# A change to a kernel

A Trainium2 kernel in raw Bass. Each change is traced through the code before it is run; then its result is given, and at the end why.

## The inputs

From the reference program:

~~~python
kernel_name = 'mk_adj_ffn_d1_adj_r2_6966b3'
~~~

The reference program's inputs, by name, type and shape:

~~~text
x: float32 [32, 256, 256]
adj: float32 [32, 256, 256]
L0_gnn_W1: float32 [256, 256]
L0_gnn_b1: float32 [256]
L0_gnn_W2: float32 [256, 256]
L0_gnn_b2: float32 [256]
L0_gnn_W3: float32 [256, 256]
L0_gnn_b3: float32 [256]
L0_ffn_W_hash: float32 [4, 256]
L0_ffn_W1: float32 [64, 256, 1024]
L0_ffn_b1: float32 [64, 1024]
L0_ffn_W2: float32 [64, 1024, 256]
L0_ffn_b2: float32 [64, 256]
~~~

## The kernel

This version passes the check below. Parts that the changes do not touch are left out, as marked.

~~~python
import concourse.bass as bass
from concourse import mybir
from contextlib import ExitStack
def gnn_then_hash_routed_experts(
    nc: bass.Bass,
    x: bass.AP,
    adj: bass.AP,
    gw1: bass.AP,
    gb1: bass.AP,
    gw2: bass.AP,
    gb2: bass.AP,
    gw3: bass.AP,
# ... lines 13 to 19 left out
):
# ... lines 21 to 23 left out
    i32 = mybir.dt.int32
    ALU = mybir.AluOpType
    ACT = mybir.ActivationFunctionType
    AX = mybir.AxisListType
    P = 128
    B, N, D = x.shape
    E, _, F = ew1.shape
    K = 2
    T = B * N
    CAP = -(-(T * K * 5) // (E * 4))
    EPS = 1e-5
    BUCKET_SCALE = 8.0
    PAIRS = B // 2
    TPP = 2 * N // P
    KD = D // P
    NT = T // P
    JF = F // P
    WIDTHS = [128, 192, 256, CAP]
    PLAIN = 192
    HIDDEN_RING = 4
    FILL = P
# ... lines 45 to 65 stand in the diff
            return ctx.enter_context(nc.sbuf_tensor(name, shape, dt))
        def sem(name):
            return ctx.enter_context(nc.semaphore(name))
        ident = sb("ident", [P, P])
# ... lines 70 to 76 stand in the diff
            ones_f = sb1("ones_f", [P, P])
# ... lines 78 to 84 stand in the diff
            gw3_sb = sb1("gw3_sb", [P, KD, D])
            gb1_sb = sb1("gb1_sb", [P, KD])
            gb2_sb = sb1("gb2_sb", [P, KD])
# ... lines 88 to 98 stand in the diff
            s2 = sb1("s2", [P, 2, KD, D])
# ... lines 100 to 108 stand in the diff
            floor_i = sb1("floor_i", [P, 3, K * TPP], i32)
            floor_f = sb1("floor_f", [P, 3, K * TPP])
            bucket = sb1("bucket", [P, K * TPP])
            same = sb1("same", [P, TPP])
            onehot = sb1("onehot", [P, K, TPP, E], bf16)
# ... lines 114 to 123 stand in the diff
        w1_lo = sb("w1_lo", [P, KD, F], fp32r)
        h_hi = sb("h_hi", [P, JF, CAP], fp32r)
        h_lo = sb("h_lo", [P, JF, CAP], fp32r)
        hid = sb("hid", [P, HIDDEN_RING, CAP])
# ... lines 128 to 140 stand in the diff
        COUNTS = ps[:, 7, 0:E]
        XT_BANKS, H_BANK, H_BANKS, Y_BANK2 = ps[:, 0:2, :], 2, 4, 6
        def bank(b, g):
            return ps[:, 4 * g + b, :].rearrange("p (k n) -> p k n", k=2)
        def y_bank(c, m):
            return ps[0:m, Y_BANK2 + c // 2, (c % 2) * D:(c % 2) * D + D]
        S = {n: sem(n) for n in """
# ... lines 148 to 156 stand in the diff
        w1_loaded = [sem(f"w1_loaded{s}") for s in range(2)]
# ... lines 158 to 164 stand in the diff
            return 2 * j + u // 2 + HALF * (u % 2)
        def later(j, u, d):
            return j + (u + d) // U, (u + d) % U
        def uses(j, u):
            return 2 * j + u // 2 + 1
        def rounds_sent(eng, j, u, d):
            at, place = later(j, u, d)
            eng.wait_ge(y_sent[place], SENT * (at + 1))
# ... lines 173 to 197 left out
        def passed(eng):
            eng.sem_inc(S["passed"], 1)
        def is_first(i):
            return isinstance(i, int) and i == 0
        def is_last(i, n):
            return isinstance(i, int) and i == n - 1
        @block.sync
        def _(sp):
            def load_x(i):
                sp.dma_start(x_in[:, :, :], x_tok[bass.ds(i * 2 * N, 2 * N), :].rearrange(
                    "(t p) d -> p t d", p=P)).then_inc(S["x_loaded"], 16)
# ... lines 209 to 217 stand in the diff
            def load_w2(j, u, h):
                sp.dma_start(w2_half[:, h, :, :], ew2[expert(j, u), h * F // 2:(h + 1) * F // 2, :].rearrange(
                    "(f p) d -> p f d", p=P)).then_inc(w2_loaded[h], 16)
            def load_b2(j, u):
                sp.dma_start(eb2_bc[:, u % 2, :], eb2[expert(j, u), :].partition_broadcast(
# ... lines 223 to 226 left out
            with nc.allow_non_contiguous_dma(reason="256 bias values, once"):
                sp.dma_start(gb1_sb[:, :], gb1.rearrange("(k p) -> p k", p=P)).then_inc(S["consts_in"], 16)
                sp.dma_start(gb2_sb[:, :], gb2.rearrange("(k p) -> p k", p=P)).then_inc(S["consts_in"], 16)
            sp.dma_start(gw2_sb[:, :, :], gw2.rearrange("(k p) d -> p k d", p=P)).then_inc(S["consts_in"], 16)
            sp.dma_start(gw3_sb[:, :, :], gw3.rearrange("(k p) d -> p k d", p=P)).then_inc(S["consts_in"], 16)
            sp.dma_start(gb3_bc[:, :], gb3.partition_broadcast(P)).then_inc(S["consts_in"], 16)
            for k in range(K):
# ... lines 234 to 246 stand in the diff
                load_b2(0, u)
            def fill(j, u, n):
                sp.dma_start(rows_hbm[bass.ds(expert(j, u) * STRIDE + n, FILL), :],
                             empty_row[:, :]).then_inc(filled[u], 16)
            def load_rows(j, u, n):
# ... lines 252 to 254 left out
                def body(w):
# ... lines 256 to 259 left out
                    if rest:
                        sp.dma_start(xr[0:rest, u, full, :], rows_hbm[bass.ds(
                            row + full * P, rest), :]).then_inc(xr_loaded[u], 16 if full else 32)
                by_width(sp, n, body)
            sp.wait_ge(S["count_made"], 1)
            passed(sp)
# ... lines 266 to 271 stand in the diff
            def round_of_loads(j):
                n = first_counts if is_first(j) else counts_of(sp, mybir.EngineType.SP, j, 2)
                for u in range(U):
                    i = U * j + u
                    if not (is_last(j, E // U) and u >= 2):
                        fill(*later(j, u, 2), n[u + 2])
                    if not (is_first(j) and u < 2):
                        sp.wait_ge(S["hid_ps"], JF * (i - 1))
# ... lines 280 to 288 left out
                            load_w2(j, u, h)
                    if not (is_first(j) and u < 2):
                        sp.wait_ge(S["y_made"], i - 1)
                        load_b2(j, u)
# ... lines 293 to 305 stand in the diff
            nc.gpsimd.memset(ones_f[:, :], 1.0)
# ... lines 307 to 334 stand in the diff
                                        ALU.add).then_inc(S["pool_step"], 1)
                pool.wait_ge(S["pool_step"], 2 * i + 2)
                nc.gpsimd.tensor_tensor(run_cnt[:, :], run_cnt[:, :], two_cnt[:, 0, :], ALU.add).then_inc(S["pool_step"], 1)
                pool.wait_ge(S["pool_step"], 2 * i + 3)
# ... lines 339 to 344 stand in the diff
                    for t in range(TPP):
                        c = k * TPP + t
                        nc.gpsimd.indirect_dma_start(
# ... lines 348 to 384 stand in the diff
                with pool.If(n > PLAIN):
                    for q in range(4):
                        pool.wait_ge(S["w1_hi"], 2 * i + q // 2 + 1)
                        cols = slice(q * F // 4, (q + 1) * F // 4)
                        nc.gpsimd.tensor_tensor(w1_lo[:, :, cols], w1_sb[:, u % 2, :, cols],
                                                w1_hi[:, :, cols].bitcast(fp32), ALU.subtract).then_inc(S["w1_lo"], 1)
                with pool.Else():
                    pool.wait_ge(S["w1_hi"], 2 * i + 2)
                    passed(pool)
                    for q in range(4):
                        pool.drain().then_inc(S["w1_lo"], 1)
                pool.wait_ge(S["w2_hi"], 2 * i + 2)
                nc.gpsimd.tensor_tensor(w2_low[:, u % 2, JF // 2:, :], w2_half[:, 1, :, :],
                                        w2_hi[:, u % 2, JF // 2:, :].bitcast(fp32), ALU.subtract).then_inc(w2_lo[1], 1)
# ... lines 399 to 408 left out
        def _(act):
            act.wait_ge(S["consts_in"], 16 * N_CONSTS)
            def out_of_psum(to, frm, ready, done, g_no):
                act.wait_ge(ready, g_no + 1)
                nc.scalar.copy(to, frm).then_inc(done, 1)
            def relu_out(to, g, b, bias, ready, done, g_no):
                act.wait_ge(ready, g_no + 1)
                for hb in range(KD):
                    last = nc.scalar.activation(to[:, g, hb, :], bank(b, g)[:, hb, :], ACT.Relu,
                                                bias=bias[:, hb:hb + 1])
# ... lines 419 to 424 stand in the diff
                        act.wait_ge(S["o3_ps"], 2 * (i - 1) + g + 1)
                    out_of_psum(adj_t[:, g, :, :], bank(T_BANK, g), S["adj_t_ps"], S["adj_t_sb"], 2 * i + g)
                for g in range(2):
                    out_of_psum(y_t[:, g, :, :], bank(Y_BANK, g), S["y_ps"], S["y_sb"], 2 * i + g)
                for g in range(2):
                    relu_out(h1_t, g, H1_BANK, gb1_sb, S["h1_ps"], S["h1_sb"], 2 * i + g)
                for g in range(2):
# ... lines 432 to 440 stand in the diff
            def w2_hi_parts(j, u):
                i = U * j + u
                if not (is_first(j) and u < 2):
                    act.wait_ge(S["down_done"], i - 1)
                for h in range(2):
                    act.wait_ge(w2_loaded[h], 16 * (i + 1))
                    nc.scalar.copy(w2_hi[:, u % 2, h * JF // 2:(h + 1) * JF // 2, :],
                                   w2_half[:, h, :, :]).then_inc(S["w2_hi"], 1)
            w2_hi_parts(0, 0)
            def round_of_gelus(j):
                n = counts_of(act, mybir.EngineType.Activation, j, 0)
                for u in range(U):
                    i = U * j + u
                    bias = bass.ds(expert(j, u), 1)
                    def body(w):
                        for f in range(JF):
                            if f == 0 and w > PLAIN and not (is_first(j) and u == 0):
                                act.wait_ge(S["down_done"], i)
                            act.wait_ge(S["hid_ps"], JF * i + f + 1)
                            if not (is_first(j) and u == 0 and f < HIDDEN_RING):
                                act.wait_ge(S["hid_lo"], JF // 2 * i + (f - HIDDEN_RING) // 2 + 1)
                            h_ps = ps[:, H_BANK + f % H_BANKS, 0:w]
                            last = nc.scalar.activation(hid[:, f % HIDDEN_RING, 0:w], h_ps, ACT.Gelu,
                                                        bias=eb1_t[:, f, bias])
                            if w > PLAIN:
                                last = nc.scalar.activation(h_hi[:, f, 0:w], h_ps, ACT.Gelu, bias=eb1_t[:, f, bias])
                            last.then_inc(S["gelu_done"], 1)
                    by_width(act, n[u], body)
# ... lines 469 to 532 stand in the diff
                        last = nc.vector.tensor_tensor_reduce(
                            out=prod[:, c, :], in0=payload[:, 0, t, 0:D], in1=hash_bc[:, k, :], scale=1.0,
                            scalar=0.0, op0=ALU.mult, op1=ALU.add, accum_out=score[:, c:c + 1])
                step(last)
                step(nc.vector.tensor_scalar(floor_i[:, 0, :], score[:, :], BUCKET_SCALE, None, ALU.mult))
                step(nc.vector.tensor_copy(floor_f[:, 0, :], floor_i[:, 0, :]))
# ... lines 539 to 549 left out
                if not is_first(i):
                    dve.wait_ge(S["run_made"], i)
                nc.vector.tensor_tensor(tile_cnt[:, :, :], onehot[:, 0, :, :], onehot[:, 1, :, :],
                                        ALU.add).then_inc(S["cnt_made"], 1)
            def slots(i):
                dve.wait_ge(S["prefix_ps"], i + 1)
# ... lines 556 to 582 stand in the diff
                    assert made["n"] - at == PER_PAIR, (made["n"] - at, PER_PAIR)
                    made["base"], made["n"] = 0, made["n"] + (PAIRS - 3) * PER_PAIR
            pairs(dve, pair_of_graphs)
            slots(PAIRS - 1)
            dve.wait_ge(S["total_ps"], 1)
            nc.vector.tensor_scalar(count[:, :].rearrange("p (a h) -> p h a", h=2),
                                    COUNTS.rearrange("p (h a) -> p h a", h=2), float(CAP), None,
                                    ALU.min).then_inc(S["count_made"], 1)
            dve.wait_ge(S["count_made"], 1)
            passed(dve)
            def hidden_parts(j, u, n):
                i = U * j + u
                def body(w):
                    for g in range(JF // 2):
                        fs = slice(2 * g, 2 * g + 2)
                        ring = hid[:, 2 * g % HIDDEN_RING:2 * g % HIDDEN_RING + 2, 0:w]
                        if g == 0 and w <= PLAIN and not (is_first(j) and u == 0):
                            dve.wait_ge(S["down_done"], i)
                        dve.wait_ge(S["gelu_done"], JF * i + 2 * g + 2)
                        if w <= PLAIN:
                            nc.vector.tensor_copy(h_hi[:, fs, 0:w], ring).then_inc(S["hid_hi"], 1)
                        else:
                            dve.sem_inc(S["hid_hi"], 1)
                        dve.wait_ge(S["hid_hi"], JF // 2 * i + g + 1)
                        nc.vector.tensor_tensor(h_lo[:, fs, 0:w], ring, h_hi[:, fs, 0:w].bitcast(fp32),
                                                ALU.subtract).then_inc(S["hid_lo"], 1)
                by_width(dve, n, body)
            def next_operands(j, u, n):
                i = U * j + u
                def body(w):
                    if w > PLAIN:
                        dve.wait_ge(w1_loaded[u % 2], 16 * uses(j, u))
                        for h in range(2):
                            cols = slice(h * F // 2, (h + 1) * F // 2)
                            nc.vector.tensor_copy(w1_hi[:, :, cols], w1_sb[:, u % 2, :, cols]).then_inc(S["w1_hi"], 1)
                    else:
                        for h in range(2):
                            dve.drain().then_inc(S["w1_hi"], 1)
                    if not (is_first(j) and u < 2):
                        dve.wait_ge(S["hid_ps"], JF * (i - 1))
                    dve.wait_ge(S["xt_ps"], i + 1)
                    if w > PLAIN:
                        nc.vector.tensor_copy(xt_hi[:, u % 2, :, 0:w], XT_BANKS[:, :, 0:w]).then_inc(S["xt_hi"], 1)
                        dve.wait_ge(S["xt_hi"], i + 1)
                        nc.vector.tensor_tensor(xt_lo[:, u % 2, :, 0:w], XT_BANKS[:, :, 0:w],
                                                xt_hi[:, u % 2, :, 0:w].bitcast(fp32),
                                                ALU.subtract).then_inc(S["xt_sb"], 1)
                    else:
                        for k, done in enumerate((S["xt_hi"], S["xt_sb"])):
                            nc.vector.tensor_copy(xt[:, u % 2, k, 0:w], XT_BANKS[:, k, 0:w]).then_inc(done, 1)
                by_width(dve, n, body)
            def w2_lo_half(j, u):
                dve.wait_ge(S["w2_hi"], 2 * (U * j + u) + 1)
                nc.vector.tensor_tensor(w2_low[:, u % 2, 0:JF // 2, :], w2_half[:, 0, :, :],
# ... lines 637 to 657 stand in the diff
            def round_of_results(j):
                n = first_counts if is_first(j) else counts_of(dve, mybir.EngineType.DVE, j, 1)
                for u in range(U):
                    hidden_parts(j, u, n[u])
                    if not (is_last(j, E // U) and u == 3):
                        next_operands(*later(j, u, 1), n[u + 1])
# ... lines 664 to 680 stand in the diff
            pe.wait_ge(S["consts_in"], 16 * N_CONSTS)
            pe.wait_ge(S["eb1_loaded"], 16)
            def product(to, lhs, rhs, done):
                for b in range(KD):
                    for k in range(KD):
                        last = nc.tensor.matmul(to[:, b, :], lhs(k, b), rhs(k), start=(k == 0), stop=(k == KD - 1))
                last.then_inc(done, 1)
            def half(b):
                return slice(b * P, b * P + P)
            for f in range(JF):
                last = nc.tensor.transpose(ps[:, 3, f * E:f * E + E], eb1_in[:, f * P:f * P + P], ident[0:E, 0:E])
            last.then_inc(S["b1_ps"], 1)
            def prefix(i):
                pe.wait_ge(S["cnt_made"], i + 1)
                if not is_first(i):
                    pe.wait_ge(S["run_made"], i)
# ... lines 697 to 702 left out
                nc.tensor.matmul(PREFIX, ones_b[:, :], run_cnt[:, :].unsqueeze(1).to_broadcast([P, TPP, E]),
                                 start=False, stop=True).then_inc(S["prefix_ps"], 1)
            def pair_of_graphs(i):
                for g in range(2):
                    if g == 0:
                        pe.wait_ge(S["adj_loaded"], 16 * (i + 1))
                    for mb in range(KD):
                        for nb in range(KD):
                            last = nc.tensor.transpose(bank(T_BANK, g)[:, mb, half(nb)],
                                                       adj_in[:, 2 * g + nb, half(mb)], ident[:, :])
                    last.then_inc(S["adj_t_ps"], 1)
                for g in range(2):
                    pe.wait_ge(S["xn_made"], i + 1)
# ... lines 716 to 718 left out
                for g in range(2):
                    pe.wait_ge(S["y_sb"], 2 * i + g + 1)
                    if not is_first(i):
                        pe.wait_ge(S["x1_made"], 2 * (i - 1) + g + 1)
                    product(bank(H1_BANK, g), lambda k, b: gw1_sb[:, k, half(b)],
                            lambda k: y_t[:, g, k, :], S["h1_ps"])
                for g in range(2):
                    pe.wait_ge(S["h1_sb"], 2 * i + g + 1)
                    if is_first(i):
                        pe.wait_ge(S["b1_sb"], 1)
                    elif g == 0:
                        pe.wait_ge(S["prefix_read"], i)
# ... lines 731 to 748 left out
            pe.wait_ge(S["run_made"], PAIRS)
            nc.tensor.matmul(COUNTS, ones_b[:, :], run_cnt[:, :], start=True, stop=True).then_inc(S["total_ps"], 1)
            pe.wait_ge(S["count_made"], 1)
            passed(pe)
            def rows_in(j, u):
                pe.wait_ge(xr_loaded[u], 32 * (j + 1))
                if not (is_first(j) and u == 0):
                    pe.wait_ge(S["xt_sb"], U * j + u)
                for c, m in blocks(CAP):
                    for k in range(KD):
                        last = nc.tensor.transpose(XT_BANKS[:, k, c * P:c * P + m], xr[0:m, u, c, half(k)],
                                                   ident[0:m, 0:m])
                last.then_inc(S["xt_ps"], 1)
            def up(j, u, w):
                i = U * j + u
                pe.wait_ge(w1_loaded[u % 2], 16 * uses(j, u))
                pe.wait_ge(S["xt_sb"], i + 1)
                for f in range(JF):
                    if w > PLAIN:
                        pe.wait_ge(S["w1_lo"], 4 * i + f // 2 + 1)
                    if not (is_first(j) and u == 0 and f < H_BANKS):
                        pe.wait_ge(S["gelu_done"], JF * i + f + 1 - H_BANKS)
# ... lines 771 to 776 left out
                    for at, (lhs, rhs) in enumerate(parts):
                        last = nc.tensor.matmul(to, lhs, rhs, start=(at == 0), stop=(at == len(parts) - 1))
                    last.then_inc(S["hid_ps"], 1)
            def down(j, u, w):
                i = U * j + u
                if not (is_first(j) and u == 0):
                    pe.wait_ge(S["y_made"], i)
                for c, m in blocks(w):
                    for f in range(JF):
                        if c == 0 and f % (JF // 2) == 0:
                            pe.wait_ge(w2_lo[f // (JF // 2)], i + 1)
                        if c == 0 and f % 2 == 0:
                            pe.wait_ge(S["hid_lo"], JF // 2 * i + f // 2 + 1)
                        for at, (hp, wp) in enumerate(((h_hi, w2_hi), (h_hi, w2_low), (h_lo, w2_hi))):
                            last = nc.tensor.matmul(y_bank(c, m), hp[:, f, c * P:c * P + m],
                                                    wp[:, u % 2, f, :], start=(f == 0 and at == 0),
                                                    stop=(f == JF - 1 and at == 2))
                last.then_inc(S["down_done"], 1)
            rows_in(0, 0)
            def round_of_products(j):
                n = counts_of(pe, mybir.EngineType.PE, j, 0)
                for u in range(U):
                    def body(w):
                        up(j, u, w)
                        if not (is_last(j, E // U) and u == 3):
                            rows_in(*later(j, u, 1))
                        down(j, u, w)
                    by_width(pe, n[u], body)
# ... lines 805 to 811 stand in the diff
    from concourse import mybir as _mybir
    from concourse.bass_utils import run_bass_kernel_spmd as _run
    nc = _bacc.Bacc("TRN2", target_bir_lowering=False, num_devices=1)
    arrays, args = {}, []
    for name in _INS:
        a = _np.ascontiguousarray(inputs[name])
        arrays[f"in_{name}_dram"] = a
        args.append(nc.dram_tensor(f"in_{name}_dram", a.shape, _mybir.dt.from_np(a.dtype), kind="ExternalInput").ap())
    for i, (shape, dtype) in enumerate(_OUTS):
        dt = _mybir.dt.from_np(_np.dtype(dtype))
        args.append(nc.dram_tensor(f"out_{i}_dram", shape, dt, kind="ExternalOutput").ap())
# ... lines 823 to 826 stand in the diff
~~~

## The check

Each version is built for the chip and then run in the instruction-level simulator with its race detector on. The run must end, and the outputs must be finite and agree with the reference within bounds. A version can fail by a data race, a semaphore race, a deadlock, NaN or inf, wrong values, a read of memory that it has not written, or a refusal by the build. The simulator fills memory that was never written with NaN and refuses most reads of bytes that still belong to an earlier tile. The race detector takes semaphore waits and drains, with what follows from them, as order. Queue order serves between TensorE's matmuls and transposes, except in the row-tile case below; on another engine it does not order a compute instruction's write after an earlier compute instruction's read, whatever the distance. It also counts as data races, when nothing orders them, two engines on one PSUM bank and 32-partition quadrant, reads included; two matmuls from different row tiles of one tiling mode into one bank and quadrant; and two Pool instructions in which different Q7 cores both read or both write the same 16 partitions, the cores being counted from each operand's start partition. A wait on an engine's compute instruction covers its earlier compute instructions. Most reads of SBUF or PSUM bytes last written under another tensor's name are refused, padding included.

## Change 1, to the kernel above

~~~diff
--- before.py
+++ after.py
@@ -45,21 +45,16 @@
     STRIDE = CAP + FILL
     CB = -(-CAP // P)
     ROW = D + 4
-    NONE = float(1 << 20)
+    ID, WEIGHT = D, D + 1
+    DROPPED = float(1 << 20)
     U = 4
     HALF = E // 2
-    LOADED = 16
-    SENT = 48
-    G = KD * F // (K * D)
-    LAST = NT // G
-    ZROWS = 8
+    SENT = 16 * CB
     def blocks(w):
         return [(c, min(P, w - c * P)) for c in range(-(-w // P))]
     rows_hbm = nc.dram_tensor("expert_rows", (E * STRIDE, ROW), fp32, kind="Internal").ap()
-    pairs_hbm = nc.dram_tensor("pair_results", (T * K, D), fp32, kind="Internal").ap()
     x_tok = x.rearrange("b n d -> (b n) d")
     adj_tok = adj.rearrange("b n m -> (b n) m")
-    out_tok = out.rearrange("b n d -> (b n) d")
     ctx = ExitStack()
     with ctx:
         def sb(name, shape, dt=fp32):
@@ -70,7 +65,7 @@
         eb1_t = sb("eb1_t", [P, JF, E])
         empty_row = sb("empty_row", [FILL, ROW])
         count = sb("count", [P, E], i32)
-        x1 = sb("x1", [P, NT, D])
+        lane = sb("lane", [P, 1])
         with ExitStack() as first:
             def sb1(name, shape, dt=fp32):
                 return first.enter_context(nc.sbuf_tensor(name, shape, dt))
@@ -78,7 +73,7 @@
             ones_b = sb1("ones_b", [P, P], bf16)
             before = sb1("before", [P, P], bf16)
             expert_no = sb1("expert_no", [P, E])
-            pair_id = sb1("pair_id", [P, PAIRS, K, TPP], i32)
+            token_no = sb1("token_no", [P, PAIRS, TPP])
             minus_half = sb1("minus_half", [P, TPP])
             gw1_sb = sb1("gw1_sb", [P, KD, D])
             gw2_sb = sb1("gw2_sb", [P, KD, D])
@@ -88,11 +83,11 @@
             gb3_bc = sb1("gb3_bc", [P, D])
             hash_bc = sb1("hash_bc", [P, K, D])
             eb1_in = sb1("eb1_in", [E, F])
-            zeros_t = sb1("zeros", [P, ZROWS * D])
             x_in = sb1("x_in", [P, TPP, D])
             adj_in = sb1("adj_in", [P, TPP, N])
             xn = sb1("xn", [P, TPP, D])
-            xb3_t = sb1("xb3", [P, TPP, D])
+            xb3 = sb1("xb3", [P, TPP, D])
+            x1 = sb1("x1", [P, TPP, D])
             adj_t = sb1("adj_t", [P, 2, KD, N])
             y_t = sb1("y_t", [P, 2, KD, N])
             h1_t = sb1("h1_t", [P, 2, KD, N])
@@ -100,9 +95,10 @@
             h2_t = sb1("h2_t", [P, 2, KD, N])
             s3 = sb1("s3", [P, 2, KD, D])
             stats = sb1("stats", [P, TPP, 6])
-            mv = sb1("mv", [P, TPP, 2])
-            var_e = sb1("var_e", [P, TPP])
-            rstd = sb1("rstd", [P, 4, TPP])
+            mv = sb1("mv", [P, 2, TPP, 2])
+            var_e = sb1("var_e", [P, 2, TPP])
+            rstd = sb1("rstd", [P, 2, 4, TPP])
+            shift = sb1("shift", [P, TPP])
             payload = sb1("payload", [P, K, TPP, ROW])
             prod = sb1("prod", [P, K * TPP, D])
             score = sb1("score", [P, K * TPP])
@@ -114,10 +110,10 @@
             tile_cnt = sb1("tile_cnt", [P, TPP, E], bf16)
             two_cnt = sb1("two_cnt", [P, 2, E], bf16)
             run_cnt = sb1("run_cnt", [P, E], bf16)
-            picked_t = sb1("picked", [P, K * TPP * E])
+            picked = sb1("picked", [P, K * TPP * E])
             pos = sb1("pos", [P, 3, K * TPP])
+            both = sb1("both", [P, 2, TPP])
             slot = sb1("slot", [P, K * TPP], i32)
-        zeros, xb3, picked = zeros_t[:, :], xb3_t[:, :, :], picked_t[:, :]
         w2_hi = sb("w2_hi", [P, 2, JF, D], fp32r)
         w2_low = sb("w2_low", [P, 2, JF, D], fp32r)
         w1_hi = sb("w1_hi", [P, KD, F], fp32r)
@@ -128,13 +124,14 @@
         xt_hi = sb("xt_hi", [P, 2, KD, CAP], fp32r)
         xt_lo = sb("xt_lo", [P, 2, KD, CAP], fp32r)
         xt = sb("xt", [P, 2, KD, CAP])
+        y_sum = sb("y_sum", [P, CB, D])
         y_out = sb("y_out", [P, 2, CB, D])
+        row_no = sb("row_no", [P, 2, CB])
+        row_i = sb("row_i", [P, U, CB], i32)
         xr = sb("xr", [P, U, CB, ROW])
         eb2_bc = sb("eb2_bc", [P, 2, D])
         w2_half = sb("w2_half", [P, 2, JF // 2, D])
         w1_sb = sb("w1_sb", [P, 2, KD, F])
-        pr_in = w1_sb[:, :, :, :].rearrange("p s k (t d) -> p s (k t) d", d=2 * D).rearrange(
-            "p s t (k d) -> p s t k d", k=K)
         ps = ctx.enter_context(nc.psum_tensor("ps", [P, 8, 512], fp32))
         T_BANK, Y_BANK, H1_BANK, S2_BANK, H2_BANK, S3_BANK, O3_BANK = 0, 1, 2, 3, 0, 1, 2
         PREFIX = ps[:, 3, 0:TPP * E]
@@ -148,9 +145,9 @@
             adj_loaded x_loaded consts_in eb1_loaded consts_made
             adj_t_ps y_ps h1_ps s2_ps h2_ps s3_ps o3_ps
             adj_t_sb y_sb h1_sb s2_sb h2_sb s3_sb x1_made
-            xn_made xb3_made x_free var_made rough_made cnt_made prefix_ps prefix_read run_made
-            slots_made rows_sent pairs_zeroed total_ps count_made b1_ps b1_sb dve_step pool_step
-            xt_ps xt_sb hid_ps gelu_done hid_hi hid_lo down_done xt_hi w1_hi w1_lo w2_hi y_made summed stored passed""".split()}
+            xn_made xb3_made scale_made var_made rough_made cnt_made prefix_ps prefix_read run_made
+            slots_made rows_made rows_copied rows_sent x1_stored spare_zeroed rows_known y_summed total_ps count_made b1_ps b1_sb dve_step pool_step
+            xt_ps xt_sb hid_ps gelu_done hid_hi hid_lo down_done xt_hi w1_hi w1_lo w2_hi y_made passed""".split()}
         y_sent = [sem(f"y_sent{u}") for u in range(U)]
         filled = [sem(f"filled{u}") for u in range(U)]
         xr_loaded = [sem(f"xr_loaded{u}") for u in range(U)]
@@ -158,7 +155,6 @@
         w2_loaded = [sem(f"w2_loaded{h}") for h in range(2)]
         w2_lo = [sem(f"w2_lo{h}") for h in range(2)]
         b2_loaded = [sem(f"b2_loaded{s}") for s in range(2)]
-        pr_loaded = [sem(f"pr_loaded{s}") for s in range(2)]
         N_CONSTS = 8
         block = ctx.enter_context(nc.Block())
         def expert(j, u):
@@ -209,9 +205,10 @@
             def load_adj(i):
                 sp.dma_start(adj_in[:, :, :], adj_tok[bass.ds(i * 2 * N, 2 * N), :].rearrange(
                     "(t p) d -> p t d", p=P)).then_inc(S["adj_loaded"], 16)
-            def zero_pairs(i):
-                sp.dma_start(pairs_hbm[bass.ds(i * P * ZROWS, P * ZROWS), :].rearrange(
-                    "(p r) d -> p (r d)", p=P), zeros).then_inc(S["pairs_zeroed"], 16)
+            def store_x1(i):
+                sp.wait_ge(S["x1_made"], 2 * i + 2)
+                sp.dma_start(out[bass.ds(i * 2 * N, 2 * N), :].rearrange("(t p) d -> p t d", p=P),
+                             x1[:, :, :]).then_inc(S["x1_stored"], 16)
             def load_w1(j, u):
                 sp.dma_start(w1_sb[:, u % 2, :, :], ew1[expert(j, u)].rearrange(
                     "(k p) f -> p k f", p=P)).then_inc(w1_loaded[u % 2], 16)
@@ -234,13 +231,15 @@
                 sp.dma_start(hash_bc[:, k, :], w_hash[k, :].partition_broadcast(P)).then_inc(S["consts_in"], 16)
             sp.dma_start(eb1_in[:, :], eb1).then_inc(S["eb1_loaded"], 16)
             sp.wait_ge(S["consts_made"], 1)
+            sp.dma_start(out[T:T + P, :], xr[:, 0, 0, 0:D]).then_inc(S["spare_zeroed"], 16)
             with sp.Fori(1, PAIRS) as i:
                 sp.wait_ge(S["adj_t_ps"], 2 * i)
                 load_adj(i)
-                sp.wait_ge(S["x_free"], 2 * i)
+                sp.wait_ge(S["xn_made"], i)
+                sp.wait_ge(S["xb3_made"], i)
                 load_x(i)
-                zero_pairs(i - 1)
-            zero_pairs(PAIRS - 1)
+                store_x1(i - 1)
+            store_x1(PAIRS - 1)
             for u in range(2):
                 load_w1(0, u)
                 load_w2(0, 0, u)
@@ -266,6 +265,7 @@
             first_counts = counts_of(sp, mybir.EngineType.SP, 0, 2)
             fill(0, 0, first_counts[0])
             fill(0, 1, first_counts[1])
+            sp.wait_ge(S["spare_zeroed"], 16)
             sp.wait_ge(S["rows_sent"], 16 * K * NT)
             passed(sp)
             load_rows(0, 0, first_counts[0])
@@ -293,13 +293,6 @@
             rounds(sp, round_of_loads)
             for u in range(U):
                 sp.wait_ge(y_sent[u], SENT * (E // U))
-            pair_rows = pairs_hbm.rearrange("(t k) d -> t (k d)", k=K)
-            with sp.Fori(0, LAST // 2) as q:
-                for s in range(2):
-                    sp.wait_ge(S["summed"], 2 * q + s + 1)
-                    sp.dma_start(pr_in[:, s, :, :, :].rearrange("p t k d -> p t (k d)"),
-                                 pair_rows[bass.ds((2 * q + s) * G * P, G * P), :].rearrange(
-                                     "(t p) d -> p t d", p=P)).then_inc(pr_loaded[s], 16)
         @block.gpsimd
         def _(pool):
             nc.gpsimd.memset(xr[:, :, :, :], 0.0)
@@ -307,28 +300,28 @@
             nc.gpsimd.memset(ones_b[:, :], 1.0)
             nc.gpsimd.memset(run_cnt[:, :], 0.0)
             nc.gpsimd.memset(minus_half[:, :], -0.5)
-            nc.gpsimd.memset(zeros, 0.0)
             nc.gpsimd.memset(payload[:, :, :, :], 0.0)
             nc.gpsimd.memset(empty_row[:, :], 0.0).then_inc(S["pool_step"], 1)
             pool.wait_ge(S["pool_step"], 1)
-            nc.gpsimd.memset(empty_row[:, D:D + 1].bitcast(i32), T * K)
+            nc.gpsimd.memset(empty_row[:, ID:ID + 1], float(T))
             nc.gpsimd.affine_select(out=ident[:, :], in_=ones_f[:, :], compare_op=ALU.is_equal, fill=0.0, base=0,
                                     pattern=[[-1, P]], channel_multiplier=1)
             nc.gpsimd.affine_select(out=before[:, :], in_=ones_b[:, :], compare_op=ALU.is_gt, fill=0.0, base=0,
                                     pattern=[[1, P]], channel_multiplier=-1)
             nc.gpsimd.iota(expert_no[:, :], pattern=[[1, E]], base=0, channel_multiplier=0,
                            allow_small_or_imprecise_dtypes=True)
-            nc.gpsimd.iota(pair_id[:, :, :, :], pattern=[[TPP * P * K, PAIRS], [1, K], [P * K, TPP]], base=0,
-                           channel_multiplier=K).then_inc(S["consts_made"], 1)
+            nc.gpsimd.iota(lane[:, :], pattern=[[1, 1]], base=0, channel_multiplier=1,
+                           allow_small_or_imprecise_dtypes=True)
+            nc.gpsimd.iota(token_no[:, :, :], pattern=[[TPP * P, PAIRS], [P, TPP]], base=0, channel_multiplier=1,
+                           allow_small_or_imprecise_dtypes=True).then_inc(S["consts_made"], 1)
             pool.wait_ge(S["consts_in"], 16 * N_CONSTS)
             def add_b3(i):
                 pool.wait_ge(S["x_loaded"], 16 * (i + 1))
                 if not is_first(i):
                     pool.wait_ge(S["x1_made"], 2 * i)
-                nc.gpsimd.tensor_tensor(xb3, x_in[:, :, :], gb3_bc[:, :].unsqueeze(1).to_broadcast([P, TPP, D]),
+                nc.gpsimd.tensor_tensor(xb3[:, :, :], x_in[:, :, :],
+                                        gb3_bc[:, :].unsqueeze(1).to_broadcast([P, TPP, D]),
                                         ALU.add).then_inc(S["xb3_made"], 1)
-                pool.wait_ge(S["xb3_made"], i + 1)
-                pool.sem_inc(S["x_free"], 1)
             def count_pair(i):
                 pool.wait_ge(S["prefix_ps"], i + 1)
                 nc.gpsimd.tensor_tensor(two_cnt[:, :, :], tile_cnt[:, 0:2, :], tile_cnt[:, 2:4, :],
@@ -339,6 +332,7 @@
                 nc.gpsimd.tensor_tensor(run_cnt[:, :], run_cnt[:, :], two_cnt[:, 1, :], ALU.add).then_inc(S["run_made"], 1)
                 pool.wait_ge(S["run_made"], i + 1)
             def send_rows(i):
+                pool.wait_ge(S["rows_copied"], i + 1)
                 pool.wait_ge(S["slots_made"], i + 1)
                 passed(pool)
                 for k in range(K):
@@ -348,37 +342,40 @@
                             out=rows_hbm, out_offset=bass.IndirectOffsetOnAxis(ap=slot[:, c:c + 1], axis=0),
                             in_=payload[:, k, t, :], in_offset=None, bounds_check=E * STRIDE - 1,
                             oob_is_err=False).then_inc(S["rows_sent"], 16)
-            def rough_rstd(n):
+            def rough_rstd(which, n):
                 pool.wait_ge(S["var_made"], n)
-                nc.gpsimd.tensor_tensor(rstd[:, 0, :], var_e[:, :], minus_half[:, :], ALU.pow).then_inc(
-                    S["rough_made"], 1)
-            rough_rstd(1)
+                nc.gpsimd.tensor_tensor(rstd[:, which, 0, :], var_e[:, which, :], minus_half[:, :],
+                                        ALU.pow).then_inc(S["rough_made"], 1)
+            rough_rstd(0, 1)
             def pair_of_graphs(i):
+                if not is_first(i):
+                    rough_rstd(1, 2 * i + 1)
                 add_b3(i)
+                if not is_last(i, PAIRS):
+                    rough_rstd(0, 2 * i + 2)
                 if not is_first(i):
                     count_pair(i - 1)
-                if not is_last(i, PAIRS):
-                    rough_rstd(2 * i + 2)
-                if not is_first(i):
                     send_rows(i - 1)
-                rough_rstd(2 * i + 3 if not is_last(i, PAIRS) else 2 * PAIRS)
             pairs(pool, pair_of_graphs)
+            rough_rstd(1, 2 * PAIRS)
             count_pair(PAIRS - 1)
             send_rows(PAIRS - 1)
-            pool.wait_ge(S["pairs_zeroed"], 16 * PAIRS)
+            pool.wait_ge(S["x1_stored"], 16 * PAIRS)
+            pool.wait_ge(S["spare_zeroed"], 16)
             pool.wait_ge(S["count_made"], 1)
             passed(pool)
             def send_results(j, u, n):
                 def body(w):
+                    if not (is_first(j) and u == 0):
+                        rounds_sent(pool, j, u, -1)
                     pool.wait_ge(S["y_made"], U * j + u + 1)
                     passed(pool)
                     cs = blocks(w)
                     for c, m in cs:
                         nc.gpsimd.indirect_dma_start(
-                            out=pairs_hbm, out_offset=bass.IndirectOffsetOnAxis(
-                                ap=xr[0:m, u, c, D:D + 1].bitcast(i32), axis=0),
-                            in_=y_out[0:m, u % 2, c, :], in_offset=None, bounds_check=T * K - 1,
-                            oob_is_err=False).then_inc(y_sent[u], SENT - 16 * (len(cs) - 1) if c == 0 else 16)
+                            out=out, out_offset=bass.IndirectOffsetOnAxis(ap=row_i[0:m, u, c:c + 1], axis=0),
+                            in_=y_out[0:m, u % 2, c, :], in_offset=None, bounds_check=T + P - 1,
+                            compute_op=ALU.add).then_inc(y_sent[u], SENT - 16 * (len(cs) - 1) if c == 0 else 16)
                 by_width(pool, n, body)
             def lo_parts(j, u, n):
                 i = U * j + u
@@ -419,6 +416,13 @@
                 last.then_inc(done, 1)
             act.wait_ge(S["b1_ps"], 1)
             nc.scalar.copy(eb1_t[:, :, :].rearrange("p f e -> p (f e)"), ps[:, 3, :]).then_inc(S["b1_sb"], 1)
+            def normalise(i):
+                act.wait_ge(S["scale_made"], i + 1)
+                for t in range(TPP):
+                    last = nc.scalar.activation(xn[:, t, :], x_in[:, t, :], ACT.Identity,
+                                                scale=rstd[:, 0, 3, t:t + 1], bias=shift[:, t:t + 1])
+                last.then_inc(S["xn_made"], 1)
+            normalise(0)
             def pair_of_graphs(i):
                 for g in range(2):
                     if not is_first(i):
@@ -432,9 +436,16 @@
                     out_of_psum(s2[:, g, :, :], bank(S2_BANK, g), S["s2_ps"], S["s2_sb"], 2 * i + g)
                 for g in range(2):
                     relu_out(h2_t, g, H2_BANK, gb2_sb, S["h2_ps"], S["h2_sb"], 2 * i + g)
+                if not is_first(i):
+                    act.wait_ge(S["rows_made"], i)
+                    nc.scalar.copy(payload[:, 1, :, 0:D], payload[:, 0, :, 0:D]).then_inc(S["rows_copied"], 1)
                 for g in range(2):
                     out_of_psum(s3[:, g, :, :], bank(S3_BANK, g), S["s3_ps"], S["s3_sb"], 2 * i + g)
+                if not is_last(i, PAIRS):
+                    normalise(i + 1)
             pairs(act, pair_of_graphs)
+            act.wait_ge(S["rows_made"], PAIRS)
+            nc.scalar.copy(payload[:, 1, :, 0:D], payload[:, 0, :, 0:D]).then_inc(S["rows_copied"], 1)
             act.wait_ge(S["count_made"], 1)
             act.wait_ge(S["b1_sb"], 1)
             passed(act)
@@ -469,64 +480,61 @@
                     if not (is_last(j, E // U) and u == 3):
                         w2_hi_parts(*later(j, u, 1))
             rounds(act, round_of_gelus)
-            with act.Fori(0, LAST) as q:
-                act.wait_ge(S["summed"], q + 3)
-                act.dma_start(out_tok[bass.ds(q * G * P, G * P), :].rearrange("(t p) d -> p t d", p=P),
-                              x1[:, bass.ds(q * G, G), :]).then_inc(S["stored"], 16)
-            act.wait_ge(S["stored"], 16 * LAST)
         @block.vector
         def _(dve):
-            PER_PAIR = 6 + 17 + 3
+            PER_PAIR = 6 + 4 + 16
             made = {"base": 0, "n": 0}
             def step(ins):
                 made["n"] += 1
                 ins.then_inc(S["dve_step"], 1)
                 dve.wait_ge(S["dve_step"], made["base"] + made["n"])
-            def norm_scale(src, n_norm):
+            def variances(which, src):
                 for t in range(TPP):
                     last = nc.vector.bn_stats(stats[:, t, :], src(t))
                 step(last)
                 passed(dve)
                 for t in range(TPP):
-                    last = nc.vector.bn_aggr(mv[:, t, :], stats[:, t, :])
+                    last = nc.vector.bn_aggr(mv[:, which, t, :], stats[:, t, :])
                 step(last)
-                nc.vector.tensor_scalar(var_e[:, :], mv[:, :, 1], EPS, None, ALU.add).then_inc(S["var_made"], 1)
+                nc.vector.tensor_scalar(var_e[:, which, :], mv[:, which, :, 1], EPS, None,
+                                        ALU.add).then_inc(S["var_made"], 1)
+            def scales(which, n_norm):
+                r = rstd[:, which, :, :]
                 dve.wait_ge(S["rough_made"], n_norm)
-                step(nc.vector.tensor_tensor(rstd[:, 1, :], rstd[:, 0, :], rstd[:, 0, :], ALU.mult))
-                step(nc.vector.tensor_tensor(rstd[:, 2, :], rstd[:, 1, :], var_e[:, :], ALU.mult))
-                step(nc.vector.tensor_scalar(rstd[:, 1, :], rstd[:, 2, :], -0.5, 1.5, ALU.mult, ALU.add))
-                step(nc.vector.tensor_tensor(rstd[:, 3, :], rstd[:, 0, :], rstd[:, 1, :], ALU.mult))
-            def first_norm(i, n_norm):
+                step(nc.vector.tensor_tensor(r[:, 1, :], r[:, 0, :], r[:, 0, :], ALU.mult))
+                step(nc.vector.tensor_tensor(r[:, 2, :], r[:, 1, :], var_e[:, which, :], ALU.mult))
+                step(nc.vector.tensor_scalar(r[:, 1, :], r[:, 2, :], -0.5, 1.5, ALU.mult, ALU.add))
+                step(nc.vector.tensor_tensor(r[:, 3, :], r[:, 0, :], r[:, 1, :], ALU.mult))
+            def first_variances(i):
                 dve.wait_ge(S["x_loaded"], 16 * (i + 1))
-                norm_scale(lambda t: x_in[:, t, :], n_norm)
-                if not is_first(i):
-                    dve.wait_ge(S["y_ps"], 2 * i)
-                for t in range(TPP):
-                    last = nc.vector.tensor_scalar(xn[:, t, :], x_in[:, t, :], mv[:, t, 0:1], rstd[:, 3, t:t + 1],
-                                                   ALU.subtract, ALU.mult)
-                last.then_inc(S["xn_made"], 1)
-                dve.wait_ge(S["xn_made"], i + 1)
-                dve.sem_inc(S["x_free"], 1)
+                if not is_first(i):
+                    dve.wait_ge(S["xn_made"], i)
+                variances(0, lambda t: x_in[:, t, :])
+            def first_scales(i, n_norm):
+                scales(0, n_norm)
+                nc.vector.scalar_tensor_tensor(out=shift[:, :], in0=mv[:, 0, :, 0], scalar=-1.0,
+                                               in1=rstd[:, 0, 3, :], op0=ALU.mult,
+                                               op1=ALU.mult).then_inc(S["scale_made"], 1)
             def residual(i):
                 dve.wait_ge(S["xb3_made"], i + 1)
+                if not is_first(i):
+                    dve.wait_ge(S["x1_stored"], 16 * i)
                 for g in range(2):
                     dve.wait_ge(S["o3_ps"], 2 * i + g + 1)
-                    nc.vector.tensor_tensor(x1[:, bass.ds(TPP * i + 2 * g, 2), :], bank(O3_BANK, g),
+                    nc.vector.tensor_tensor(x1[:, 2 * g:2 * g + 2, :], bank(O3_BANK, g),
                                             xb3[:, 2 * g:2 * g + 2, :], ALU.add).then_inc(S["x1_made"], 1)
                 dve.wait_ge(S["x1_made"], 2 * i + 2)
                 passed(dve)
             def second_norm(i):
-                norm_scale(lambda t: x1[:, bass.ds(TPP * i + t, 1), :], 2 * i + 3 if not is_last(i, PAIRS)
-                           else 2 * PAIRS)
+                variances(1, lambda t: x1[:, t, :])
+                scales(1, 2 * i + 3 if not is_last(i, PAIRS) else 2 * PAIRS)
                 if not is_first(i):
                     dve.wait_ge(S["rows_sent"], 16 * K * TPP * i)
-                nc.vector.tensor_copy(payload[:, :, :, D:D + 1].rearrange("p k t o -> p k (t o)").bitcast(i32),
-                                      pair_id[:, bass.ds(i, 1), :, :].rearrange("p o k t -> p (o k) t"))
                 for t in range(TPP):
-                    last = nc.vector.tensor_scalar(payload[:, 0, t, 0:D], x1[:, bass.ds(TPP * i + t, 1), :],
-                                                   mv[:, t, 0:1], rstd[:, 3, t:t + 1], ALU.subtract, ALU.mult)
-                step(last)
-                nc.vector.tensor_copy(payload[:, 1, :, 0:D], payload[:, 0, :, 0:D])
+                    last = nc.vector.tensor_scalar(payload[:, 0, t, 0:D], x1[:, t, :], mv[:, 1, t, 0:1],
+                                                   rstd[:, 1, 3, t:t + 1], ALU.subtract, ALU.mult)
+                last.then_inc(S["rows_made"], 1)
+                dve.wait_ge(S["rows_made"], i + 1)
                 for k in range(K):
                     for t in range(TPP):
                         c = k * TPP + t
@@ -556,27 +564,38 @@
                 if not is_first(i):
                     dve.wait_ge(S["rows_sent"], 16 * K * TPP * i)
                 nc.vector.tensor_tensor(
-                    picked.rearrange("p (k c) -> p k c", k=K),
+                    picked[:, :].rearrange("p (k c) -> p k c", k=K),
                     onehot[:, :, :, :].rearrange("p k t e -> p k (t e)"),
                     PREFIX.unsqueeze(1).to_broadcast([P, K, TPP * E]), ALU.mult).then_inc(S["prefix_read"], 1)
                 dve.wait_ge(S["prefix_read"], i + 2)
-                step(nc.vector.tensor_reduce(pos[:, 0, :], picked.rearrange("p (c e) -> p c e", e=E), AX.X, ALU.add))
+                step(nc.vector.tensor_reduce(pos[:, 0, :], picked[:, :].rearrange("p (c e) -> p c e", e=E), AX.X, ALU.add))
                 step(nc.vector.tensor_tensor(pos[:, 0, TPP:2 * TPP], pos[:, 0, TPP:2 * TPP], same[:, :], ALU.add))
                 nc.vector.scalar_tensor_tensor(out=pos[:, 1, :], in0=bucket[:, :], scalar=float(STRIDE),
                                                in1=pos[:, 0, :], op0=ALU.mult, op1=ALU.add)
-                step(nc.vector.tensor_scalar(pos[:, 2, :], pos[:, 0, :], float(CAP), NONE, ALU.is_ge, ALU.mult))
-                nc.vector.tensor_tensor(slot[:, :], pos[:, 1, :], pos[:, 2, :], ALU.add).then_inc(S["slots_made"], 1)
+                nc.vector.tensor_scalar(pos[:, 2, :], pos[:, 0, :], float(CAP), DROPPED, ALU.is_ge, ALU.mult)
+                step(nc.vector.scalar_tensor_tensor(out=both[:, 0, :], in0=pos[:, 0, TPP:2 * TPP], scalar=float(CAP),
+                                                    in1=same[:, :], op0=ALU.is_lt, op1=ALU.mult))
+                nc.vector.tensor_scalar(both[:, 1, :], same[:, :], float(T), None, ALU.mult)
+                number = token_no[:, bass.ds(i, 1), :].rearrange("p o t -> p (o t)")
+                nc.vector.tensor_scalar(payload[:, 0, :, WEIGHT], both[:, 0, :], 1.0 / K, 1.0 / K, ALU.mult, ALU.add)
+                nc.vector.tensor_copy(payload[:, 0, :, ID], number)
+                step(nc.vector.tensor_tensor(slot[:, :], pos[:, 1, :], pos[:, 2, :], ALU.add))
+                nc.vector.tensor_tensor(payload[:, 1, :, ID], both[:, 1, :], number,
+                                        ALU.max).then_inc(S["slots_made"], 1)
                 dve.wait_ge(S["slots_made"], i + 1)
             dve.sem_inc(S["prefix_read"], 1)
-            first_norm(0, 1)
+            first_variances(0)
+            first_scales(0, 1)
             def pair_of_graphs(i):
                 at = made["n"]
                 if not isinstance(i, int):
                     made["base"] = (i - 1) * PER_PAIR
+                if not is_last(i, PAIRS):
+                    first_variances(i + 1)
                 if not is_first(i):
                     slots(i - 1)
                 if not is_last(i, PAIRS):
-                    first_norm(i + 1, 2 * i + 2)
+                    first_scales(i + 1, 2 * i + 2)
                 residual(i)
                 second_norm(i)
                 if not isinstance(i, int):
@@ -637,21 +656,36 @@
                                         w2_hi[:, u % 2, 0:JF // 2, :].bitcast(fp32), ALU.subtract).then_inc(w2_lo[0], 1)
             def results_out(j, u, n):
                 i = U * j + u
+                ids = xr[:, u, :, ID:ID + 1].rearrange("p c o -> p (c o)")
+                dve.wait_ge(S["xt_ps"], i + 1)
+                nc.vector.tensor_scalar(row_no[:, u % 2, :], ids, float(T), lane[:, 0:1], ALU.is_ge,
+                                        ALU.mult).then_inc(S["rows_known"], 1)
+                if not (is_first(j) and u < 2):
+                    rounds_sent(dve, j, u, -2)
+                dve.wait_ge(S["rows_known"], i + 1)
+                nc.vector.tensor_tensor(row_i[:, u, :], row_no[:, u % 2, :], ids, ALU.add)
+                def weigh(c, m):
+                    return nc.vector.tensor_scalar(y_out[0:m, u % 2, c, :], y_sum[0:m, c, :],
+                                                   xr[0:m, u, c, WEIGHT:WEIGHT + 1], None, ALU.mult)
                 def waits():
                     dve.wait_ge(b2_loaded[u % 2], 16 * uses(j, u))
-                    if not (is_first(j) and u < 2):
-                        rounds_sent(dve, j, u, -2)
                     dve.wait_ge(S["down_done"], i + 1)
                 with dve.If(n < P + 1):
                     waits()
-                    nc.vector.tensor_tensor(y_out[:, u % 2, 0, :], y_bank(0, P), eb2_bc[:, u % 2, :],
-                                            ALU.add).then_inc(S["y_made"], 1)
+                    nc.vector.tensor_tensor(y_sum[:, 0, :], y_bank(0, P), eb2_bc[:, u % 2, :],
+                                            ALU.add).then_inc(S["y_summed"], 1)
+                    dve.wait_ge(S["y_summed"], i + 1)
+                    weigh(0, P).then_inc(S["y_made"], 1)
                 with dve.Else():
                     waits()
-                    nc.vector.tensor_tensor(y_out[:, u % 2, 0:2, :], ps[:, Y_BANK2, :].rearrange("p (c d) -> p c d", c=2),
+                    nc.vector.tensor_tensor(y_sum[:, 0:2, :], ps[:, Y_BANK2, :].rearrange("p (c d) -> p c d", c=2),
                                             eb2_bc[:, u % 2, :].unsqueeze(1).to_broadcast([P, 2, D]), ALU.add)
-                    nc.vector.tensor_tensor(y_out[0:CAP - 2 * P, u % 2, 2, :], y_bank(2, CAP - 2 * P),
-                                            eb2_bc[0:CAP - 2 * P, u % 2, :], ALU.add).then_inc(S["y_made"], 1)
+                    nc.vector.tensor_tensor(y_sum[0:CAP - 2 * P, 2, :], y_bank(2, CAP - 2 * P),
+                                            eb2_bc[0:CAP - 2 * P, u % 2, :], ALU.add).then_inc(S["y_summed"], 1)
+                    dve.wait_ge(S["y_summed"], i + 1)
+                    for c, m in blocks(CAP):
+                        last = weigh(c, m)
+                    last.then_inc(S["y_made"], 1)
             first_counts = counts_of(dve, mybir.EngineType.DVE, 0, 1)
             next_operands(0, 0, first_counts[0])
             w2_lo_half(0, 0)
@@ -664,17 +698,6 @@
                         w2_lo_half(*later(j, u, 1))
                     results_out(j, u, n[u])
             rounds(dve, round_of_results)
-            dve.sem_inc(S["summed"], 2)
-            base = made["n"]
-            with dve.Fori(0, LAST // 2) as q:
-                for s in range(2):
-                    dve.wait_ge(pr_loaded[s], 16 * (q + 1))
-                    nc.vector.tensor_tensor(pr_in[:, s, :, 0, :], pr_in[:, s, :, 0, :], pr_in[:, s, :, 1, :],
-                                            ALU.add).then_inc(S["dve_step"], 1)
-                    dve.wait_ge(S["dve_step"], base + 2 * q + s + 1)
-                    tiles = x1[:, bass.ds((2 * q + s) * G, G), :]
-                    nc.vector.scalar_tensor_tensor(out=tiles, in0=pr_in[:, s, :, 0, :], scalar=1.0 / K, in1=tiles,
-                                                   op0=ALU.mult, op1=ALU.add).then_inc(S["summed"], 1)
         @block.tensor
         def _(pe):
             pe.wait_ge(S["consts_made"], 1)
@@ -805,7 +828,7 @@
             rounds(pe, round_of_products)
 _INS = ['x', 'adj', 'L0_gnn_W1', 'L0_gnn_b1', 'L0_gnn_W2', 'L0_gnn_b2', 'L0_gnn_W3', 'L0_gnn_b3',
         'L0_ffn_W_hash', 'L0_ffn_W1', 'L0_ffn_b1', 'L0_ffn_W2', 'L0_ffn_b2']
-_OUTS = [((32, 256, 256), 'float32')]
+_OUTS = [((32 * 256 + 128, 256), 'float32')]
 def kernel(**inputs):
     import numpy as _np
     import concourse.bacc as _bacc
@@ -823,4 +846,4 @@
     gnn_then_hash_routed_experts(nc, *args)
     r = _run(nc, [arrays], core_ids=[0])
     got = tuple(r.results[0][f"out_{i}_dram"] for i in range(len(_OUTS)))
-    return got[0]
+    return got[0][:32 * 256].reshape(32, 256, 256)
~~~

### Trace

1. The diff in order.
- Constants: `ID, WEIGHT = D, D + 1`, `DROPPED`, `SENT = 16 * CB`; `pairs_hbm` and `out_tok` go.
- Buffers: `x1` shrinks to one pair; new `lane`, `token_no`, `shift`, `both`, `y_sum`, `row_no`, `row_i`; `mv`, `var_e`, `rstd` get a `which` index; `zeros`, `pair_id`, `pr_in` go.
- Semaphores: `scale_made`, `rows_made`, `rows_copied`, `x1_stored`, `spare_zeroed`, `rows_known`, `y_summed` arrive; `x_free`, `pairs_zeroed`, `summed`, `stored`, `pr_loaded` go.
- SP: stores x1 per pair into `out` and zeroes spare rows; the final loads go.
- Pool: other constants, reordered `rough_rstd`, accumulating scatter into `out`.
- ACT: `normalise` and the payload copy; final stores go.
- DVE: norms split, `slots` writes id and weight, `results_out` weighs; final sum goes.
- Output: 32*256+128 rows, cut on the host.

2. Sizes. The 512-wide bank holding JF*E and WIDTHS ending in CAP fit E=64, F=1024, JF=8. Then T=8192, CAP=320, CB=3, STRIDE=448, SENT=48, TPP=4, PAIRS=16. The first-stage buffers sum to about 81 KB. The second-stage ones in front of `xr` sum to about 99 KB. Thus `xr`, `w2_half` and `w1_sb` lie clear of the first stage, and the early memset and weight loads are safe. The total is near 150 KB, so space is no matter.

3. Can the norm handshake deadlock? `var_made` on DVE: `first_variances(0)` gives 1, pair 0 gives 2 and 3, pair 1 gives 4 and 5, the last pair gives 32. Pool: `rough_rstd(0, 1)`; pair 0 waits 2; pair 1 waits 3, then `add_b3(1)`, then 4; after pair 15, `rough_rstd(1, 2 * PAIRS)` waits 32. DVE `scales` waits 1, 2, 3, 4 and finally 32. SP at i=1 needs `xn_made` 1 and `xb3_made` 1, both made without x(1). `residual(1)` needs `x1_stored` 16, issued after `load_x(1)`. No cycle appears.

4. Is `PER_PAIR = 6 + 4 + 16` right? First norm: 2+4 steps. `slots`: tensor_reduce, same-add, `both[:, 0]`, slot, which is 4. The second norm loses the one payload step, 17 to 16. The counts agree.

5. Pair buffers. `normalise(i+1)` overwrites `xn` after ACT has waited for `y_ps` of pair i, so PE has finished reading. `first_variances(i+1)` waits `xn_made` i+1 before rewriting `mv[:, 0]`. `load_x` waits `xn_made` and `xb3_made`; the former follows `scale_made`, which covers the bn_stats reads. All close.

6. Payload ordering. DVE makes rows 0 and `rows_made`; ACT copies `0:D` into k=1, then `rows_copied`; Pool waits for it and for `slots_made`. DVE rewrites payload only after `rows_sent` 16*K*TPP*i. Columns ID and WEIGHT are disjoint from ACT's `0:D`. No race.

7. Does the last x1 store race with stage two? Its bytes fall at about 31 to 35 KB of the region, where `w1_hi` begins at 32768. DVE may write `w1_hi` after `w1_loaded[0]`, with no printed DVE wait for the sixteenth `x1_stored`. `load_w1` follows the store from the same SP. The Trainium skill, under DMA bandwidth and descriptors, says a later descriptor's completion on one queue means that the earlier finished reading; how both transfers split over engines, 128 partitions each, matches. `counts_of` is in left-out lines 173 to 197, so any further barrier cannot be seen. A small doubt remains.

8. Row ids. A real row keeps number n < 8192. An empty row has ID T, so `(id >= T) * lane + id` gives 8192+p, at most 8319 = `T + P - 1`. `row_i` is covered by `y_made`, a later DVE instruction. Rewriting it at i+4 follows `rounds_sent(dve, j, u, -2)`, and Pool's chain of `rounds_sent(..., -1)` covers older experts. The `row_no` read at i-2 precedes `y_summed`, which was waited for; the `y_sum` read at i-1 precedes `rows_known` of i, also waited for. All close.

9. Accumulation. Pool waits `x1_stored` 256 and `spare_zeroed` 16 before adding, and each expert's scatter waits for the preceding expert's. Inside one expert, up to three chunks are in flight; real tokens are unique since a same-bucket second choice is sent to a spare row. Could spare rows collide between chunks? Lane p of chunk 0 and of chunk 2 both name T+p when both hold ID T. The skill warns that accumulates on the same bytes can lose additions. The host returns only `[:32 * 256]`, so values are unharmed; whether the detector resolves indirect rows is not shown. A possible race, not a certain one.

10. Weights: who writes each? `weigh` multiplies by `xr[0:m, u, c, WEIGHT:WEIGHT + 1]`, loaded from `rows_hbm`, filled from `payload[:, k, t, :]`. For k=0, `slots` writes `payload[:, 0, :, WEIGHT]` = both/2 + 1/2: 0.5 for different buckets, 1.0 where both choices share a bucket and the second is kept. For k=1 the printed writes are `memset(payload[:, :, :, :], 0.0)`, ACT's copy of `0:D` (which stops before column 257), and `payload[:, 1, :, ID]`. Does any of them set `payload[:, 1, :, WEIGHT]`? None but the memset, which leaves it 0.0. Left-out lines 539 to 549 also belong to the earlier kernel, which had no weight column and used only column D beyond the data.

11. Effect. Take a token with buckets 5 and 9. Its k=0 row carries 0.5, so expert 5 adds y5/2. Its k=1 row carries its true id and weight 0.0, so expert 9 adds 0*y9. The earlier kernel added `1.0 / K` times the sum of both. Only same-bucket tokens come out right, plus tokens whose k=1 row would have been dropped. Most tokens lose half the expert contribution, finite and on every schedule. The column was written by memset, so no NaN or unwritten read precedes it.

12. Weighing. The certain fault is the second choice's weight, left at 0.0, which should show as wrong values at the comparison. The spare-row collision in step 9 and the aliasing in step 7 are only possible detector reports. The forecast is finite but wrong outputs.

Verdict before the run: it gives wrong values (chance of passing: 4 in 100).

### Result

The version failed with a data race.

~~~text
RaceCondition: Single-core race (core 0)
READ(out_0_dram) without proper synchronization with prior op WRITE(out_0_dram) that updates y_sent2 to 208, but this READ only waited on y_sent2 >= 192. Both are SDMA packets (numbered per (queue, engine) ring, over the whole run, in the order their producers registered them): prior is packet #164 on SWDGE queue 0 (qPoolDynamic) engine 3; current is packet #165 on SWDGE queue 0 (qPoolDynamic) engine 3: same ring (engine 3), but no packet from #164 up to (not including) #165 carries DMB, and a bit on the later packet itself orders nothing before it. Remedy: DMB on the earlier packet (or one be [cut]
Prior Instruction I-1776 :  PL DMACopy out=[dt.float32@out_0_dram_set:[[256, 8320], [1, 256]]] in=[dt.float32@y_out_set:[[1536, 128], [1, 256]], dt.int32@row_i_set+6:[[12, 128], [1, 1]], R[Pool_val_8319_1774]] queue=qPoolDynamic mode=Copy oob_is_err=True cce_op=AluOpType.add single_packet=False ant_dge_precooked=False  update:S[y_sent2]+=16
Current Instruction I-1779 :  PL DMACopy out=[dt.float32@out_0_dram_set:[[256, 8320], [1, 256]]] in=[dt.float32@y_out_set+256:[[1536, 128], [1, 256]], dt.int32@row_i_set+7:[[12, 128], [1, 1]], R[Pool_val_8319_1777]] queue=qPoolDynamic mode=Copy oob_is_err=True cce_op=AluOpType.add single_packet=False ant_dge_precooked=False  update:S[y_sent2]+=16
~~~

## Trying a fix

Step 9's spare-row collision: `row_i_set+6` and `+7` are expert `u`=2's chunks 0 and 1. At `j`=4, chunk 0 raises `y_sent2` from 192 to 208, unwaited by chunk 1. A per-chunk wait orders them. Step 10's unset second `WEIGHT` also needs `1.0 / K`. The remedy is cut.

~~~diff
--- before.py
+++ after.py
@@ -305,4 +305,5 @@
             pool.wait_ge(S["pool_step"], 1)
             nc.gpsimd.memset(empty_row[:, ID:ID + 1], float(T))
+            nc.gpsimd.memset(payload[:, 1, :, WEIGHT:WEIGHT + 1], 1.0 / K)
             nc.gpsimd.affine_select(out=ident[:, :], in_=ones_f[:, :], compare_op=ALU.is_equal, fill=0.0, base=0,
                                     pattern=[[-1, P]], channel_multiplier=1)
@@ -373,4 +374,7 @@
                     cs = blocks(w)
                     for c, m in cs:
+                        if c > 0:
+                            pool.wait_ge(y_sent[u], SENT * j + SENT - 16 * (len(cs) - c))
+                            passed(pool)
                         nc.gpsimd.indirect_dma_start(
                             out=out, out_offset=bass.IndirectOffsetOnAxis(ap=row_i[0:m, u, c:c + 1], axis=0),
~~~

With three chunks the new waits ask for 48j+16 and 48j+32, with two chunks for 48j+32, exactly what the earlier chunks have added. Each accumulate therefore starts after the preceding one has landed, and the full count stays 48. The constant 0.5 suits every second choice that reaches a token row, and no later printed write touches that column. The remaining risk is a left-out line or a later fault that the race hid. Chance of passing: 84 in 100.

The patched version passed the check.

The run confirms that the patched version has no reported race and agrees with the reference; it was not run on a chip. The waits cure the race but order more than needed: chunks with distinct rows now wait too, so their overlap within an expert is given up. A `bounds_check` of `T - 1` with `oob_is_err=False` could skip spare rows instead; that form was not run. No run tested the `WEIGHT` memset alone, and "unset" leaves lines 539 to 549 unseen.

## Why change 1 failed

The deciding rule, that an accumulating DMA must wait for an earlier access of the same bytes, stands in the Trainium skill on DMA. Queue order cannot serve, since a read after an earlier write is not ordered even within one ring.

Before the change the scatter did not accumulate, each choice had its own row from `pair_id`, and filler rows, numbered T*K, lay past the bound and were skipped. Additions could be lost on a chip, but only in rows that `got[0][:32 * 256]` discards; the returned values would not suffer from this race.

The trace in hindsight. Step 9 found the collision and then set it aside as "A possible race, not a certain one", on the grounds that the discarded rows leave the values unharmed and that nothing showed whether the detector resolves indirect rows. A data race fails the check whatever the host returns, and here it stopped the run before any comparison. With 64 experts filled from 16384 choices, and same-bucket choices among them, shared lanes were to be expected, though the exact expert depends on the data.

Step 12 ranked by certainty and overlooked that wrong values are seen only at the end. Step 9 also left unsaid that full early chunks get ID T only from same-bucket choices.

Steps 10 and 11 hold on the printed lines, where `payload[:, 1, :, WEIGHT]` stays 0.0. No run shows the wrong values: the race came first, and the patched version sets the column and adds the waits together. Step 7's doubt concerns lines that the patch leaves unchanged; the passing run reported nothing there, which settles nothing for the chip.

To carry over. When padding rows are scattered with an accumulating DMA, check that their target rows differ across all DMAs in flight together, or that a wait on the earlier DMA's full count orders those that share a row, even if those rows are thrown away. A race met during the run comes ahead of wrong values compared at its end.
